# A change to a kernel

A Trainium2 kernel in raw Bass. Each change is traced through the code before it is run; then its result is given, and at the end why.

## The inputs

The reference program's inputs, by name, type and shape:

~~~text
L0_attn_x: float32 [4, 1024, 128]
L0_attn_w_qkv: float32 [128, 384]
L0_attn_b_qkv: float32 [384]
L0_attn_w_out: float32 [128, 128]
L0_attn_b_out: float32 [128]
L0_ffn_gate_w: float32 [16, 128]
L0_ffn_gate_bias: float32 [16]
L0_ffn_Wg: float32 [16, 64, 128]
L0_ffn_Wu: float32 [16, 64, 128]
L0_ffn_Wd: float32 [16, 128, 64]
L0_ffn_Ws_g: float32 [128, 128]
L0_ffn_Ws_u: float32 [128, 128]
L0_ffn_Ws_d: float32 [128, 128]
~~~

## The kernel

This version passes the check below. Parts that the changes do not touch are left out, as marked.

~~~python
from contextlib import ExitStack
import concourse.bass as bass
from concourse import mybir
F32 = mybir.dt.float32
F32R = mybir.dt.float32r
F16 = mybir.dt.float16
BF16 = mybir.dt.bfloat16
ALU = mybir.AluOpType
ACT = mybir.ActivationFunctionType
AX_X = mybir.AxisListType.X
P = 128
B, S, D = 4, 1024, 128
H, HD = 16, 8
HG = H // 4
HEADS = (1, 2, 3, 0)
GLOBAL = HG - 1
WINDOW = 32
BLK = 32
NBLK = S // BLK
CH = 512
NCH = S // CH
TPC = CH // P
NT = S // P
BPC = CH // BLK
LOC = CH // (2 * BLK)
E, TOPK, NGRP, TOPG = 16, 4, 4, 2
I = 64
EP = E // 2
NUP = EP + 1
ROUTE_SCALE = 2.5
LN_EPS = 1e-5
Q_SCALE = float(HD) ** -0.5
QTR = 256
ATT, EXP = (0, 1, 2), (3, 4, 5)
ACC, Y = 6, 7
BANKS = 8
LAG_PV = 4
LAG_DOWN = 3
NPROB = 6
NHID = 5
NWT = 3
SPLIT_PAIR = 6
MAX_BEFORE = 1
MAX_BEHIND = 2
CTX0 = 26
CTX1 = 38
ROUTE_PARTS = 7
C32 = {"ident": 128, "vmask": HG * BLK, "eye32": BLK, "onerow": 1, "lower": NGRP * NGRP, "win": 2 * BLK, "win0": 2 * BLK}
C16 = {"q_a": HG * P, "q_b": HG * P, "k_a": HG * P, "k_b": HG * P, "negmax": P, "eye": P}
CBF = {"identb": 128, "win": CH, "win0": CH}
def fields(sizes):
    at, out = 0, {}
    for name, n in sizes.items():
        out[name] = (at, at + n)
        at += n
    return out, at
def global_tiles():
    return [(j, c, max(BLK * j, CH * c), CH * (c + 1) - max(BLK * j, CH * c))
            for c in range(NCH) for j in range(BPC * (c + 1))]
def global_max_tiles():
    return [(j, c, min(CH, BLK * (j + 1) - CH * c)) for j in range(NBLK) for c in range(j // BPC + 1)]
GT, GM = global_tiles(), global_max_tiles()
CUT = BPC
SCORES = [NBLK // LOC] * (HG - 1) + [len(GT)]
SCORES_BEFORE = [sum(SCORES[:g]) for g in range(HG + 1)]
MAXES = [NBLK // LOC] * (HG - 1) + [len(GM)]
COST = {"up": 1920, "down": 860, "q": 640, "k": 2688, "v": 350, "vn": 860, "qsel": 516, "ksel": 516,
        "qfull": 600, "score": 500, "max": 510, "pv": 180, "proj": 2580, "outT": 365, "xT": 430, "gate": 2580,
        "cwT": 602, "route": 1120, "stats": 2500, "ln": 1500, "pads": 1560, "kpads": 1105, "ctx": 1300,
        "norm": 2000, "weights": 1200}
COLUMN = {"score": 0.54, "max": 0.9, "pv": 2.7}
PAUSES = {"pads": 10, "maxdone": 2500, "global0": 2500, "global1": 2500, "xT": 450, "q": 1547, "qk": 2600,
          "route": 450, "cwT": 1116, "out": 2, "z": 1750, "experts": 3, "second": 3, "routing": 3, "values": 3,
          "rest": 1275, "ctx": 5, "early": 2486}
def pause(name):
    return ("pause", PAUSES[name])
def cost(s):
    kind = s[0]
    if kind == "pause":
        return s[1]
    if kind in COLUMN and s[1] == GLOBAL:
        return 60 + (GM if kind == "max" else GT)[s[2]][-1] * COLUMN[kind]
    return COST.get(kind, 0)
def merged(a, b):
    at_a, at_b = sum(map(cost, a)) or 1, sum(map(cost, b)) or 1
    out, i, done_a, done_b = [], 0, 0, 0
    for step in a:
        while i < len(b) and (done_b + cost(b[i]) / 2) / at_b <= done_a / at_a:
            done_b += cost(b[i])
            out.append(b[i])
            i += 1
        out.append(step)
        done_a += cost(step)
    return out + b[i:]
WEIGHT_TILES = [("weights", kind, lo, min(lo + 4, NUP)) for kind in range(3) for lo in range(0, NUP, 4)]
def prepare_steps():
    return ([("xT", 0), ("xT", 1), pause("xT"), ("gate",)]
            + merged([pause("q"), ("q", 0), ("k", 0), ("q", 1), ("k", 1), pause("qk")] + heads_ready(0) + [pause("route")],
                     [pause("routing")] + [("route", i) for i in range(ROUTE_PARTS)]))
def value_steps():
    return [step for c in range(NCH) for step in [("vn", c)] + [("v", c, i) for i in range(4)]]
def heads_ready(g):
    maxes = [("max", g, n) for n in range(MAXES[g])]
    half = CUT if g == GLOBAL else MAXES[g] // 2
    return ([("qsel", g, c) for c in range(NCH)] + [("ksel", g, c) for c in range(NCH)] + [("pads", g), pause("pads")]
            + maxes[:half] + [("maxdone", g, 0), ("kpads", g)] + maxes[half:] + [("maxdone", g, 1)])
def operands(g):
    return [("qfull", g, c) for c in range(NCH)]
def run_steps(g, first=0, last=None):
    out, last = [], SCORES[g] if last is None else last
    for n in range(first, last + LAG_PV):
        if n < last:
            out.append(("score", g, n))
        if n >= first + LAG_PV:
            out.append(("pv", g, n - LAG_PV))
    return out
def expert_steps(c):
    out = []
    for t in range(NUP + LAG_DOWN):
        if 1 <= t <= NUP:
            out.append(("times", c, t - 1))
        if t < NUP:
            out.append(("up", c, t))
        if t >= LAG_DOWN:
            out.append(("down", c, t - LAG_DOWN))
    return out
def gate_steps(c):
    return [("z", c), pause("z"), ("z2", c)]
FIRST_EXPERTS = expert_steps(0) + gate_steps(0)
SPLIT = FIRST_EXPERTS.index(("up", 0, SPLIT_PAIR))
def output_steps():
    return [("ctx", 1, 0), pause("ctx"), ("ctx", 1, 1), ("proj", 0), ("mul", 0), ("proj", 1), ("mul", 1), ("outT", 0), ("outT", 1)]
def batch_steps(more):
    local = operands(0) + ([("stats",)] if more else [])
    for g in range(GLOBAL - 1):
        if more and g == 1:
            local += [("ln", 0), ("ln", 1)]
        local += merged(run_steps(g), heads_ready(g + 1) + [pause("maxdone")] + operands(g + 1)) + [("norm", g, 0)]
    ready = heads_ready(GLOBAL)
    cut = ready.index(("kpads", GLOBAL)) + 1
    local += merged(run_steps(GLOBAL - 1), ready[:cut] + [pause("global0")]) + [("norm", GLOBAL - 1, 0)]
    local += ready[cut:cut + MAX_BEFORE] + [("qfull", GLOBAL, 0)] + ready[cut + MAX_BEFORE:cut + MAX_BEFORE + MAX_BEHIND]
    local += merged(run_steps(GLOBAL, 0, CUT), ready[cut + MAX_BEFORE + MAX_BEHIND:] + [pause("global1"), ("qfull", GLOBAL, 1)])
    rest = run_steps(GLOBAL, CUT) + [("norm", GLOBAL, 1)]
    rest[CTX0:CTX0] = [("ctx", 0, 0)]
    rest[CTX1:CTX1] = [("ctx", 0, 1)]
    rest = [("norm", GLOBAL, 0), pause("rest")] + rest
    before = merged(local, FIRST_EXPERTS[SPLIT:] + [pause("second")] + expert_steps(1) + gate_steps(1))
    if more:
        return (before + merged(rest, prepare_steps() + [pause("cwT")] + [("cwT", c) for c in range(NCH)])
                + merged([pause("out")] + output_steps() + [pause("values")] + value_steps(), [pause("experts")] + FIRST_EXPERTS[:SPLIT]))
    out = output_steps()
    early = [("proj", 0), ("mul", 0), ("outT", 0)]
    return before + merged(rest, [pause("early")] + early) + [s for s in out if s not in early]
class Section:
    def __init__(self, steps):
        self.steps, self.place = steps, {}
        self.fills, self.empties = [0] * BANKS, [0] * BANKS
        turns = {ATT: 0, EXP: 0}
        for s in steps:
# ... lines 161 to 165 left out
                self.add(("acc", s[1], 0), ACC, 0)
            if s == ("pv", GLOBAL, CUT):
                self.add(("acc", GLOBAL, 1), Y, 0)
            if s[0] in ("pv", "down", "norm", "z", "z2", "ln", "stats", "pads", "kpads", "maxdone", "ctx", "route", "times",
                        "mul", "setup", "fill", "ones", "pause"):
                continue
            ahead = s[0] in ("qsel", "ksel", "max") and s[1] == 0
            ring = EXP if s[0] in ("up", "weights", "xT", "q", "k", "gate") or ahead else ATT
            parts = [s] if s[0] != "up" else [s + (x,) for x in ("weight", "gate", "up") if x != "weight" or s[2] < EP]
            for part in parts:
                self.add(part, ring[turns[ring] % len(ring)], 1)
                turns[ring] += 1
    def add(self, tile, bank, signalled):
        self.place[tile] = (bank, self.fills[bank], self.empties[bank])
        self.fills[bank] += signalled
        self.empties[bank] += 1
FIRST = Section([("stats",), ("fill", 0), ("ln", 0), ("ln", 1), ("setup",), ("small",)]
                + merged(prepare_steps(), [("fill", 1)] + WEIGHT_TILES) + [("vbias",), ("ones",)]
                + [("cwT", c) for c in range(NCH)] + merged(value_steps(), FIRST_EXPERTS[:SPLIT]))
BODY = Section(batch_steps(True))
LAST = Section(batch_steps(False))
class At:
    def __init__(self, section, b):
        self.section, self.b, self.steps = section, b, section.steps
        self.next = 0 if section is FIRST else b + 1
    def of(self, step):
        return self.next if step in FIRST_EXPERTS[:SPLIT] else self.b
    def bank(self, tile):
        return self.section.place[tile][0]
    def filled(self, tile):
        bank, fills, _ = self.section.place[tile]
        if self.section is FIRST:
            return fills + 1
        return self.b * BODY.fills[bank] + (FIRST.fills[bank] + fills + 1)
    def free(self, tile):
        bank, _, empties = self.section.place[tile]
        if self.section is FIRST:
            return empties + 1
        return self.b * BODY.empties[bank] + (FIRST.empties[bank] + empties + 1)
    def taken(self, tile):
        return self.free(tile) + 1
def build(nc, x, w_qkv, b_qkv, w_out, b_out, gate_w, gate_bias, Wg, Wu, Wd, Ws_g, Ws_u, Ws_d,
          c32, c16, out):
    with ExitStack() as ctx:
        def sb(name, shape, dt=F32):
            return ctx.enter_context(nc.sbuf_tensor(name, shape, dt))
        def sem(name):
            return ctx.enter_context(nc.semaphore(name))
        banks = [ctx.enter_context(nc.psum_tensor(f"bank{i}", [P, CH], F32)) for i in range(BANKS)]
# ... lines 215 to 218 left out
        def const32(name):
            return k32[:, f32at[name][0]:f32at[name][1]]
        def const16(name, g=0):
            return k16[:, f16at[name][0] + g * P:f16at[name][0] + (g + 1) * P]
        def constbf(name):
            return kbf[:, bfat[name][0]:bfat[name][1]]
        ident = const32("ident")
# ... lines 226 to 248 left out
        xres = sb("xres", [P, NT, D])
# ... lines 250 to 255 left out
        xT = sb("xT", [P, S])
        xh = sb("xh", [P, S], F32R)
        xl = sb("xl", [P, S], F32R)
        qkh = sb("qkh", [P, 2, S], F16)
        qkl = sb("qkl", [P, 2, S], F16)
        vbd = sb("vbd", [P, NBLK, HG, 2 * BLK])
        qtmp = sb("qtmp", [P, S], F16)
        qpad = sb("qpad", [P, NBLK, 4, BLK], F16)
        qall = sb("qall", [P, 2, S], F16)
        kall = sb("kall", [P, 2, S], F16)
        kpad = sb("kpad", [P, 2, NBLK, 4, BLK], F16)
        mxp = sb("mxp", [P, 2, NBLK])
        maxd = sb("maxd", [P, NBLK, BLK], F16)
        prob = stage[:].rearrange("p k t m -> p (k t m)")[:, 0:NPROB * CH].rearrange("p (n q) -> p n q", n=NPROB)
        ctxT = sb("ctxT", [P, S])
        denT = sb("denT", [P, S])
        sT = sb("sT", [P, S])
        qkf = sT[:].rearrange("p (w q) -> p w q", w=2)
        z = sb("z", [P, S])
# ... lines 275 to 297 left out
        emptied = [sem(f"bank{i}_emptied") for i in range(BANKS)]
# ... lines 299 to 311 left out
        xres_loaded = sem("xres_loaded")
# ... lines 313 to 316 left out
        xl_ready = sem("xl_ready")
        lo_ready = sem("lo_ready")
        cw_ready = sem("cw_ready")
        qpad_ready = sem("qpad_ready")
        kpad_ready = sem("kpad_ready")
        max_ready = sem("max_ready")
        maxd_ready = sem("maxd_ready")
        pv_done = sem("pv_done")
        down_done = sem("down_done")
        tz_ready = sem("tz_ready")
        z2_ready = sem("z2_ready")
        ctx_ready = sem("ctx_ready")
        hid_ready = sem("hid_ready")
        tanh_ready = sem("tanh_ready")
        o_ready = sem("o_ready")
        stored = [sem(f"stored{c}") for c in range(NCH)]
        x_v = x.rearrange("b (t p) d -> b p t d", p=P)
        out_v = out.rearrange("b (t p) d -> b p t d", p=P)
        def chunk(c):
            return slice(CH * c, CH * (c + 1))
        def sections(eng, walk):
            walk(At(FIRST, 0))
            with eng.Fori(0, B - 1) as b:
                walk(At(BODY, b))
            walk(At(LAST, B - 1))
        def all_taken(eng, at, tiles, own=None):
            last = {at.bank(tile): tile for tile in tiles}
            for bank, tile in last.items():
                if bank != own:
                    eng.wait_ge(emptied[bank], at.taken(tile))
        block = ctx.enter_context(nc.Block())
        @block.sync
        def _(sp):
            sp.dma_start(xin[:], x_v[0]).then_inc(x_loaded, 16)
            sp.dma_start(wqkv[:], w_qkv).then_inc(wqkv_loaded, 16)
            for k, (w, ws) in enumerate(((Wg, Ws_g), (Wu, Ws_u))):
                sp.dma_start(stage[:, k, 0:EP, :], w.rearrange("(t e) i h -> (e i) t h", e=2)).then_inc(weights_loaded[k], 16)
                sp.dma_start(stage[:, k, EP, :], ws).then_inc(weights_loaded[k], 16)
            sp.dma_start(k16[:], c16).then_inc(k16_loaded, 16)
            sp.dma_start(stage[:, 2, 0:EP, :].rearrange("h t (e i) -> h (t e) i", e=2),
                         Wd.rearrange("e h i -> h e i")).then_inc(weights_loaded[2], 16)
            sp.dma_start(stage[:, 2, EP, :], Ws_d).then_inc(weights_loaded[2], 16)
            def of_batch(v, b):
                return v[b] if isinstance(b, int) else v[bass.ds(b, 1)].rearrange("a p t d -> p (a t) d")
            def batch(at):
                b = at.b
                if at.section is BODY:
                    sp.wait_ge(xl_ready, NCH * b + NCH)
                    sp.dma_start(xin[:], of_batch(x_v, b + 1)).then_inc(x_loaded, 16)
                for c in range(NCH):
                    sp.wait_ge(stored[c], 16 * b + 16)
                sp.dma_start(xres[:], of_batch(x_v, b)).then_inc(xres_loaded, 16)
                for c in range(NCH):
                    sp.wait_ge(emptied[at.bank(("outT", c))], at.taken(("outT", c)))
                    sp.dma_start(of_batch(out_v, b)[:, TPC * c:TPC * (c + 1), :], xres[:, TPC * c:TPC * (c + 1), :])\
                        .then_inc(stored[c], 16)
            with sp.Fori(0, B - 1) as b:
                batch(At(BODY, b))
            batch(At(LAST, B - 1))
            for c in range(NCH):
                sp.wait_ge(stored[c], 16 * (B + 1))
        @block.tensor
        def _(pe):
            def fill(at, tile):
                pe.wait_ge(emptied[at.bank(tile)], at.free(tile))
                return banks[at.bank(tile)]
            def done(at, tile, ins):
                ins.then_inc(filled[at.bank(tile)], 1)
            def parts3(ps, w_hi, w_lo, x_hi, x_lo):
                pe.matmul(ps[:], w_hi, x_hi, start=True, stop=False)
                pe.matmul(ps[:], w_lo, x_hi, start=False, stop=False)
                return pe.matmul(ps[:], w_hi, x_lo, start=False, stop=True)
            def walk(at):
                b, opened = at.b, set()
                for s in at.steps:
# ... lines 392 to 426 left out
                    elif kind == "vn":
                        c = s[1]
                        pe.wait_ge(emptied[at.bank(("xT", c))], at.taken(("xT", c)))
                        ps = fill(at, s)
                        for i in range(TPC):
# ... lines 432 to 434 left out
                    elif kind == "v":
                        c, i = s[1], s[2]
                        if i == 0:
                            pe.wait_ge(emptied[at.bank(("vn", c))], at.taken(("vn", c)))
                        ps = fill(at, s)
                        pe.matmul(ps[:], repeat[:, i, :], vn_hi[:], start=True, stop=False)
                        done(at, s, pe.matmul(ps[:], repeat[:, i, :], vn_lo[:], start=False, stop=True))
                    elif kind == "gate":
                        tiles = [("xT", i) for i in range(NCH)] + ([("small",)] if at.section is FIRST else [])
# ... lines 444 to 450 left out
                        c = s[1]
                        pe.wait_ge(cw_ready, at.next + 1)
                        ps = fill(at, s)
                        for i in range(TPC):
                            ins = pe.transpose(ps[0:E, P * i:P * (i + 1)], cw[:, TPC * c + i, :], ident)
                        done(at, s, ins)
                    elif kind in ("qsel", "ksel", "qfull"):
                        g, c = s[1], s[2]
                        of = b if g else at.next
                        w = 1 if kind == "ksel" else 0
                        if at.section is FIRST and c == 0 and kind == "qsel":
                            pe.wait_ge(k16_loaded, 16)
                        if g == 0 and c == 0 and kind == "qsel":
                            pe.wait_ge(lo_ready, of * 2 * NCH + 2 * NCH)
                        if kind == "qfull":
                            pe.wait_ge(maxd_ready, b * HG * NCH + (g * NCH + c + 1))
                        ps = fill(at, s)
                        if kind == "qfull":
                            pe.matmul(ps[:], const16("eye"), qtmp[:, chunk(c)], start=True, stop=False)
                            ins = pe.matmul(ps[:], const16("negmax"), maxd[:, BPC * c:BPC * (c + 1), :],
                                            start=False, stop=True)
                        else:
                            n = "qk"[w]
                            pe.matmul(ps[:], const16(n + "_a", g), qkh[:, w, chunk(c)], start=True, stop=False)
                            ins = pe.matmul(ps[:], const16(n + "_b", g), qkl[:, w, chunk(c)], start=False, stop=True)
                        done(at, s, ins)
                    elif kind == "max":
                        g, n = s[1], s[2]
                        of = b if g else at.next
                        if n == 0:
                            if at.section is FIRST:
                                pe.wait_ge(consts_ready, 1)
                            pe.wait_ge(qpad_ready, of * HG + (g + 1))
                            all_taken(pe, at, [("ksel", g, i) for i in range(NCH)], at.bank(s))
                        ps = fill(at, s)
# ... lines 486 to 501 left out
                                                kall[:, g % 2, lo:lo + cols], start=False, stop=(i == LOC - 1),
                                                skip_group_check=True)
                        done(at, s, ins)
                    elif kind == "score":
                        g, n = s[1], s[2]
                        if n == 0 and g != GLOBAL:
                            all_taken(pe, at, [("qfull", g, i) for i in range(NCH)], at.bank(s))
                        elif g == GLOBAL and n in (0, CUT):
                            all_taken(pe, at, [("qfull", g, int(n == CUT))], at.bank(s))
                        if n == 0:
                            pe.wait_ge(kpad_ready, b * HG + (g + 1))
                        ps = fill(at, s)
                        if g == GLOBAL:
                            j, c, q0, cols = GT[n]
                            diag = q0 == BLK * j
# ... lines 517 to 531 left out
                    elif kind == "pv":
# ... lines 533 to 540 left out
                        tile = ("score", g, n)
                        pe.wait_ge(emptied[at.bank(tile)], at.taken(tile))
                        pieces = []
                        if g == GLOBAL:
# ... lines 545 to 602 left out
        def _(act):
# ... lines 604 to 609 left out
            def walk(at):
                b = at.b
                for s in at.steps:
# ... lines 613 to 641 left out
                    if kind == "up":
# ... lines 643 to 645 left out
                        gate, weight = s + ("gate",), s + ("weight",)
                        act.wait_ge(filled[at.bank(gate)], at.filled(gate))
                        if i >= NHID:
                            act.wait_ge(down_done, of * NCH * NUP + (i - NHID + 1))
                        act.activation(hid[:, i % NHID, :], banks[at.bank(gate)][:], ACT.Tanh, scale=0.5).then_inc(tanh_ready, 1)
                        if t < EP:
                            iw = EP * c + t
# ... lines 653 to 655 left out
                            act.activation(wrow[:, iw % NWT, :], banks[at.bank(weight)][:], ACT.Copy)\
                                .then_inc(emptied[at.bank(weight)], 1)
                        continue
                    if kind == "z":
                        c = s[1]
                        act.wait_ge(emptied[Y], at.taken(("z", c)))
                        act.activation(tz[:], z[:, chunk(c)], ACT.Tanh, scale=0.5).then_inc(tz_ready, 1)
                        continue
                    if kind == "norm":
                        g, c = s[1], s[2]
                        done = SCORES_BEFORE[g] + CUT if g == GLOBAL and c == 0 else SCORES_BEFORE[g + 1]
                        act.wait_ge(pv_done, b * SCORES_BEFORE[HG] + done)
                        acc, heads = banks[at.bank(("acc", g, c))], slice(32 * HEADS[g], 32 * HEADS[g] + 32)
                        for u in range(2):
                            for part, to in enumerate((ctxT, denT)):
# ... lines 671 to 674 left out
                                else:
                                    ins = act.activation(to[heads, :].rearrange("p (v u q) -> p u v q", u=2, q=QTR)[:, u],
                                                         acc[r:r + 32, :].rearrange("p (v q) -> p v q", q=QTR), ACT.Copy)
                        ins.then_inc(emptied[at.bank(("acc", g, c))], 1)
                        continue
                    if kind in ("vn", "cwT"):
                        act.wait_ge(filled[at.bank(s)], at.filled(s))
                        if kind == "vn":
                            act.activation(vn_hi[:], banks[at.bank(s)][:], ACT.Copy).then_inc(vn_hi_ready, 1)
                        else:
                            act.activation(cwT[0:E, chunk(s[1])], banks[at.bank(s)][0:E, :], ACT.Copy).then_inc(cw_hi_ready, 1)
                        continue
                    if kind not in ("xT", "q", "k", "gate", "qsel", "ksel", "qfull", "score", "proj"):
                        continue
                    ps, freed = banks[at.bank(s)], emptied[at.bank(s)]
                    act.wait_ge(filled[at.bank(s)], at.filled(s))
                    if kind == "q" and at.section is FIRST and s[1] == 0:
                        act.wait_ge(emptied[at.bank(("small",))], at.taken(("small",)))
                    if kind == "xT":
                        act.activation(xT[:, chunk(s[1])], ps[:], ACT.Copy).then_inc(freed, 1)
                    elif kind in ("q", "k"):
                        w, c = "qk".index(kind), s[1]
# ... lines 697 to 699 left out
                        act.activation(qkf[:, w, :], ps[:], ACT.Identity, bias=bias, scale=scale)
                        act.activation(qkh[:, w, chunk(c)], ps[:], ACT.Identity, bias=bias, scale=scale).then_inc(freed, 1)
                    elif kind == "gate":
                        act.activation(th[:].rearrange("p t e -> p (t e)"), ps[:, 0:NT * E], ACT.Tanh, scale=0.5)\
                            .then_inc(freed, 1)
                    elif kind == "qsel":
                        act.activation(qtmp[:, chunk(s[2])], ps[:], ACT.Copy).then_inc(freed, 1)
                    elif kind == "ksel":
                        act.activation(kall[:, s[1] % 2, chunk(s[2])], ps[:], ACT.Identity, bias=const32("onerow"))\
                            .then_inc(freed, 1)
                    elif kind == "qfull":
                        act.activation(qall[:, s[1] % 2, chunk(s[2])], ps[:], ACT.Copy).then_inc(freed, 1)
                    elif kind == "score":
                        g, n = s[1], s[2]
                        t = SCORES_BEFORE[g] + n
                        cols = GT[n][3] if g == GLOBAL else CH
                        if t >= NPROB:
                            act.wait_ge(pv_done, b * SCORES_BEFORE[HG] + (t - NPROB + 1))
                        act.activation(prob[:, t % NPROB, 0:cols], ps[:, 0:cols], ACT.Exp).then_inc(freed, 1)
                    elif kind == "proj":
                        act.activation(sT[:, chunk(s[1])], ps[:], ACT.Identity, bias=bs[:], scale=0.5).then_inc(freed, 1)
            sections(act, walk)
        @block.vector
        def _(dve):
            def credits():
                for r in emptied:
                    dve.sem_inc(r, 1)
                for st in stored:
                    dve.sem_inc(st, 16)
                dve.memset(ones_row[:], 1.0).then_inc(small_ready, 1)
                dve.memset(qpad[:], 0.0)
            def setup():
                dve.wait_ge(wqkv_loaded, 16)
                dve.tensor_copy(wqk_hi[:], wqkv[:, 0:2 * D])
                dve.drain()
                dve.tensor_tensor(wqk_lo[:], wqkv[:, 0:2 * D], wqk_hi[:].bitcast(F32), ALU.subtract)\
                    .then_inc(small_ready, 1)
            def tt(out_, a, b_, op):
                return dve.tensor_tensor(out_, a, b_, op)
            def ts(out_, a, s1, s2, op0, op1=None):
                return dve.tensor_scalar(out_, a, s1, s2, op0, op1) if op1 else dve.tensor_scalar(out_, a, s1, s2, op0)
            def routing(part):
                def over(a, shape, axis):
                    return a.unsqueeze(axis).broadcast_to(shape)
                NG = [P, NT, NGRP, NGRP]
# ... lines 745 to 817 left out
                elif part == 6:
# ... lines 819 to 821 left out
                    dve.scalar_tensor_tensor(out=cw[:], in0=msk[:], scalar=ROUTE_SCALE, in1=over(wsum[:], [P, NT, E], 2),
                                             op0=ALU.mult, op1=ALU.mult).then_inc(cw_ready, 1)
            def walk(at):
                b = at.b
                if at.section is FIRST:
                    credits()
                for s in at.steps:
# ... lines 829 to 853 left out
                    elif kind == "xT":
                        dve.wait_ge(emptied[at.bank(s)], at.taken(s))
                        dve.tensor_copy(xh[:, chunk(s[1])], xT[:, chunk(s[1])]).then_inc(xh_ready, 1)
                    elif kind == "pads":
                        g = s[1]
                        all_taken(dve, at, [("qsel", g, i) for i in range(NCH)])
                        for h in range(4):
                            r = slice(32 * h, 32 * h + 32)
                            ins = dve.tensor_copy(qpad[r, :, h, :], qtmp[r, :].rearrange("p (j q) -> p j q", q=BLK))
                        ins.then_inc(qpad_ready, 1)
                    elif kind in ("maxdone", "kpads"):
                        g = s[1]
                        if kind == "maxdone":
                            if g != GLOBAL or s[2] == 0:
                                continue
                            dve.drain()
                            tt(mxp[:, 0, BPC:NBLK], mxp[:, 0, BPC:NBLK], mxp[:, 1, BPC:NBLK], ALU.max).then_inc(max_ready, 1)
                            continue
                        all_taken(dve, at, [("ksel", g, i) for i in range(NCH)])
# ... lines 873 to 883 left out
                    elif kind == "route":
                        if s[1] == 0:
                            dve.wait_ge(emptied[at.bank(("gate",))], at.taken(("gate",)))
                        routing(s[1])
                    elif kind == "ctx":
                        c, q = s[1], CH * s[1] + QTR * s[2]
                        sums = ("acc", GLOBAL, c)
                        dve.wait_ge(emptied[at.bank(sums)], at.taken(sums))
                        dve.reciprocal(denT[:, q:q + QTR], denT[:, q:q + QTR]).then_inc(rec_ready, 1)
                    elif kind == "z":
                        c = s[1]
                        of = at.of(s)
                        dve.wait_ge(down_done, of * NCH * NUP + NUP * (c + 1))
                        tt(z[:, chunk(c)], xT[:, chunk(c)], banks[Y][:], ALU.add).then_inc(emptied[Y], 1)
                    elif kind == "z2":
                        c = s[1]
                        dve.wait_ge(tz_ready, at.of(s) * NCH + (c + 1))
                        dve.scalar_tensor_tensor(out=z[:, chunk(c)], in0=tz[:], scalar=1.0, in1=z[:, chunk(c)],
                                                 op0=ALU.add, op1=ALU.mult).then_inc(z2_ready, 1)
                    elif kind == "up":
                        i = NUP * s[1] + s[2]
# ... lines 905 to 919 left out
                    elif kind in ("weights", "small", "vbias", "vn", "v", "cwT", "max", "outT"):
# ... lines 921 to 941 left out
                        elif kind == "cwT":
                            c = s[1]
                            dve.wait_ge(cw_hi_ready, at.next * NCH + c + 1)
                            tt(cwT[32:32 + E, chunk(c)], ps[0:E, :], cwT[0:E, chunk(c)].bitcast(F32), ALU.subtract).then_inc(freed, 1)
                        elif kind == "max":
                            g, n = s[1], s[2]
# ... lines 948 to 950 left out
                            else:
                                ins = dve.tensor_reduce(mxp[:, 0, LOC * n:LOC * (n + 1)],
                                                        ps[:].rearrange("p (j q) -> p j q", q=2 * BLK), AX_X, ALU.max)
                            ins.then_inc(freed, 1)
                        elif kind == "outT":
                            c = s[1]
                            dve.wait_ge(xres_loaded, b * 16 + 16)
                            tt(xres[:, TPC * c:TPC * (c + 1), :], xres[:, TPC * c:TPC * (c + 1), :],
                               ps[:].rearrange("p (t d) -> p t d", d=D), ALU.add).then_inc(freed, 1)
            sections(dve, walk)
        @block.gpsimd
        def _(pool):
            def walk(at):
                b = at.b
                if at.section is FIRST:
                    pool.memset(half[:], -0.5)
                    pool.memset(pre[:], 0.0)
                    pool.memset(k96, 0.0).then_inc(fills_ready, 1)
                    pool.drain()
                for s in at.steps:
                    kind = s[0]
                    if kind == "stats":
                        pool.wait_ge(var_ready, at.next + 1)
                        pool.tensor_tensor(y0[:], ve[:], half[:], ALU.pow).then_inc(pow_ready, 1)
                    elif kind == "xT":
                        c = s[1]
                        pool.wait_ge(xh_ready, at.next * NCH + (c + 1))
                        pool.tensor_tensor(xl[:, chunk(c)], xT[:, chunk(c)], xh[:, chunk(c)].bitcast(F32), ALU.subtract)\
                            .then_inc(xl_ready, 1)
                    elif kind in ("q", "k"):
                        w, c = "qk".index(kind), s[1]
                        pool.wait_ge(emptied[at.bank(s)], at.taken(s))
                        pool.tensor_tensor(qkl[:, w, chunk(c)], qkf[:, w, :], qkh[:, w, chunk(c)], ALU.subtract)\
                            .then_inc(lo_ready, 1)
                    elif kind == "maxdone":
                        g, c = s[1], s[2]
                        if g == GLOBAL and c == 1:
                            pool.wait_ge(max_ready, b + 1)
                        else:
                            tile = ("max", g, CUT - 1 if g == GLOBAL else MAXES[g] // 2 * (c + 1) - 1)
                            pool.wait_ge(emptied[at.bank(tile)], at.taken(tile))
                        blocks = slice(BPC * c, BPC * (c + 1))
                        pool.tensor_tensor(maxd[:, blocks, :], mxp[:, 0, blocks].unsqueeze(2).broadcast_to([P, BPC, BLK]),
                                           const32("eye32").unsqueeze(1).broadcast_to([P, BPC, BLK]), ALU.mult)\
                            .then_inc(maxd_ready, 1)
                    elif kind == "times" and s[2] < EP:
                        c, t = s[1], s[2]
                        up, weight = ("up", c, t, "up"), ("up", c, t, "weight")
                        i, iw = NUP * c + t, EP * c + t
                        pool.wait_ge(emptied[at.bank(weight)], at.taken(weight))
                        pool.wait_ge(emptied[at.bank(up)], at.taken(up))
                        pool.tensor_tensor(hid[:, i % NHID, :], hid[:, i % NHID, :], wrow[:, iw % NWT, :], ALU.mult)\
                            .then_inc(hid_ready, 1)
                    elif kind == "ctx":
                        q = CH * s[1] + QTR * s[2]
                        pool.wait_ge(rec_ready, b * 2 * NCH + (2 * s[1] + s[2] + 1))
                        pool.tensor_tensor(ctxT[:, q:q + QTR], ctxT[:, q:q + QTR], denT[:, q:q + QTR], ALU.mult)\
                            .then_inc(ctx_ready, 1)
                    elif kind == "mul":
                        c = s[1]
                        pool.wait_ge(z2_ready, b * NCH + (c + 1))
                        pool.wait_ge(emptied[at.bank(("proj", c))], at.taken(("proj", c)))
                        pool.tensor_tensor(sT[:, chunk(c)], sT[:, chunk(c)], z[:, chunk(c)], ALU.mult).then_inc(o_ready, 1)
            sections(pool, walk)
_INS = ["L0_attn_x", "L0_attn_w_qkv", "L0_attn_b_qkv", "L0_attn_w_out", "L0_attn_b_out", "L0_ffn_gate_w",
        "L0_ffn_gate_bias", "L0_ffn_Wg", "L0_ffn_Wu", "L0_ffn_Wd", "L0_ffn_Ws_g", "L0_ffn_Ws_u", "L0_ffn_Ws_d"]
_OUTS = [((B, S, D), "float32")]
def constants():
# ... lines 1019 to 1021 left out
    f32 = {
        "ident": rows == cols,
        "vmask": np.tile(head == np.arange(BLK)[None, :] // HD, (1, HG)),
# ... lines 1025 to 1027 left out
    f32 |= {
        "lower": np.tile((np.arange(NGRP)[None, :] < np.arange(NGRP)[:, None]).reshape(1, -1), (P, 1)),
    }
    feature_head, dim = rows // HD, rows % HD
    def select(g, groups):
        out = np.zeros((P, P), bool)
        for part in groups:
            out |= cols == (feature_head - 4 * g) * BLK + part * HD + dim
        return out & (feature_head // 4 == g)
# ... lines 1037 to 1041 left out
    inside = (c >= r) & (c <= r + WINDOW)
    f32 |= {"win": np.where(inside, 0.0, -1e30), "win0": np.where(inside & (c >= BLK), 0.0, -1e30)}
    def packed(parts, sizes, dtype):
        return np.concatenate([np.asarray(parts[n]).astype(dtype) for n in sizes], 1)
    return {"c32": packed(f32, C32, np.float32),
            "c16": packed(f16, C16, np.float16)}
def kernel(**inputs):
# ... lines 1049 to 1054 left out
    for name, a in [(n, _np.ascontiguousarray(inputs[n])) for n in _INS] + list(constants().items()):
        arrays[f"in_{name}_dram"] = a
        args.append(nc.dram_tensor(f"in_{name}_dram", a.shape, _mybir.dt.from_np(a.dtype), kind="ExternalInput").ap())
    for i, (shape, dtype) in enumerate(_OUTS):
        dt = _mybir.dt.from_np(_np.dtype(dtype))
        args.append(nc.dram_tensor(f"out_{i}_dram", shape, dt, kind="ExternalOutput").ap())
# ... lines 1061 to 1065 left out
~~~

## The check

Each version is built for the chip and then run in the instruction-level simulator with its race detector on. The run must end, and the outputs must be finite and agree with the reference within bounds. A version can fail by a data race, a semaphore race, a deadlock, NaN or inf, wrong values, a read of memory that it has not written, or a refusal by the build. The simulator fills memory that was never written with NaN and refuses most reads of bytes that still belong to an earlier tile. The race detector takes semaphore waits and drains, with what follows from them, as order. Queue order serves between TensorE's matmuls and transposes, except in the row-tile case below; on another engine it does not order a compute instruction's write after an earlier compute instruction's read, whatever the distance. It also counts as data races, when nothing orders them, two engines on one PSUM bank and 32-partition quadrant, reads included; two matmuls from different row tiles of one tiling mode into one bank and quadrant; and two Pool instructions in which different Q7 cores both read or both write the same 16 partitions, the cores being counted from each operand's start partition. A wait on an engine's compute instruction covers its earlier compute instructions. Most reads of SBUF or PSUM bytes last written under another tensor's name are refused, padding included.

## Change 1, to the kernel above

~~~diff
--- before.py
+++ after.py
@@ -46,7 +46,7 @@
 CTX1 = 38
 ROUTE_PARTS = 7
 C32 = {"ident": 128, "vmask": HG * BLK, "eye32": BLK, "onerow": 1, "lower": NGRP * NGRP, "win": 2 * BLK, "win0": 2 * BLK}
-C16 = {"q_a": HG * P, "q_b": HG * P, "k_a": HG * P, "k_b": HG * P, "negmax": P, "eye": P}
+C16 = {"q_a": HG * P, "q_b": HG * P, "k_a": HG * P, "k_b": HG * P}
 CBF = {"identb": 128, "win": CH, "win0": CH}
 def fields(sizes):
     at, out = 0, {}
@@ -65,7 +65,7 @@
 SCORES_BEFORE = [sum(SCORES[:g]) for g in range(HG + 1)]
 MAXES = [NBLK // LOC] * (HG - 1) + [len(GM)]
 COST = {"up": 1920, "down": 860, "q": 640, "k": 2688, "v": 350, "vn": 860, "qsel": 516, "ksel": 516,
-        "qfull": 600, "score": 500, "max": 510, "pv": 180, "proj": 2580, "outT": 365, "xT": 430, "gate": 2580,
+        "mxT": 300, "score": 500, "max": 510, "pv": 180, "proj": 2580, "outT": 365, "xT": 430, "gate": 2580,
         "cwT": 602, "route": 1120, "stats": 2500, "ln": 1500, "pads": 1560, "kpads": 1105, "ctx": 1300,
         "norm": 2000, "weights": 1200}
 COLUMN = {"score": 0.54, "max": 0.9, "pv": 2.7}
@@ -95,7 +95,7 @@
 WEIGHT_TILES = [("weights", kind, lo, min(lo + 4, NUP)) for kind in range(3) for lo in range(0, NUP, 4)]
 def prepare_steps():
     return ([("xT", 0), ("xT", 1), pause("xT"), ("gate",)]
-            + merged([pause("q"), ("q", 0), ("k", 0), ("q", 1), ("k", 1), pause("qk")] + heads_ready(0) + [pause("route")],
+            + merged([pause("q"), ("q", 0), ("k", 0), ("q", 1), ("k", 1), pause("qk")] + heads_ready(0) + [pause("route")] + operands(0),
                      [pause("routing")] + [("route", i) for i in range(ROUTE_PARTS)]))
 def value_steps():
     return [step for c in range(NCH) for step in [("vn", c)] + [("v", c, i) for i in range(4)]]
@@ -105,7 +105,7 @@
     return ([("qsel", g, c) for c in range(NCH)] + [("ksel", g, c) for c in range(NCH)] + [("pads", g), pause("pads")]
             + maxes[:half] + [("maxdone", g, 0), ("kpads", g)] + maxes[half:] + [("maxdone", g, 1)])
 def operands(g):
-    return [("qfull", g, c) for c in range(NCH)]
+    return [("mxT", g, c) for c in range(NCH)]
 def run_steps(g, first=0, last=None):
     out, last = [], SCORES[g] if last is None else last
     for n in range(first, last + LAG_PV):
@@ -131,7 +131,7 @@
 def output_steps():
     return [("ctx", 1, 0), pause("ctx"), ("ctx", 1, 1), ("proj", 0), ("mul", 0), ("proj", 1), ("mul", 1), ("outT", 0), ("outT", 1)]
 def batch_steps(more):
-    local = operands(0) + ([("stats",)] if more else [])
+    local = [("stats",)] if more else []
     for g in range(GLOBAL - 1):
         if more and g == 1:
             local += [("ln", 0), ("ln", 1)]
@@ -139,8 +139,8 @@
     ready = heads_ready(GLOBAL)
     cut = ready.index(("kpads", GLOBAL)) + 1
     local += merged(run_steps(GLOBAL - 1), ready[:cut] + [pause("global0")]) + [("norm", GLOBAL - 1, 0)]
-    local += ready[cut:cut + MAX_BEFORE] + [("qfull", GLOBAL, 0)] + ready[cut + MAX_BEFORE:cut + MAX_BEFORE + MAX_BEHIND]
-    local += merged(run_steps(GLOBAL, 0, CUT), ready[cut + MAX_BEFORE + MAX_BEHIND:] + [pause("global1"), ("qfull", GLOBAL, 1)])
+    local += ready[cut:cut + MAX_BEFORE] + [("mxT", GLOBAL, 0)] + ready[cut + MAX_BEFORE:cut + MAX_BEFORE + MAX_BEHIND]
+    local += merged(run_steps(GLOBAL, 0, CUT), ready[cut + MAX_BEFORE + MAX_BEHIND:] + [pause("global1"), ("mxT", GLOBAL, 1)])
     rest = run_steps(GLOBAL, CUT) + [("norm", GLOBAL, 1)]
     rest[CTX0:CTX0] = [("ctx", 0, 0)]
     rest[CTX1:CTX1] = [("ctx", 0, 1)]
@@ -169,7 +169,7 @@
             if s[0] in ("pv", "down", "norm", "z", "z2", "ln", "stats", "pads", "kpads", "maxdone", "ctx", "route", "times",
                         "mul", "setup", "fill", "ones", "pause"):
                 continue
-            ahead = s[0] in ("qsel", "ksel", "max") and s[1] == 0
+            ahead = s[0] in ("qsel", "ksel", "max", "mxT") and s[1] == 0
             ring = EXP if s[0] in ("up", "weights", "xT", "q", "k", "gate") or ahead else ATT
             parts = [s] if s[0] != "up" else [s + (x,) for x in ("weight", "gate", "up") if x != "weight" or s[2] < EP]
             for part in parts:
@@ -259,13 +259,12 @@
         qkh = sb("qkh", [P, 2, S], F16)
         qkl = sb("qkl", [P, 2, S], F16)
         vbd = sb("vbd", [P, NBLK, HG, 2 * BLK])
-        qtmp = sb("qtmp", [P, S], F16)
         qpad = sb("qpad", [P, NBLK, 4, BLK], F16)
         qall = sb("qall", [P, 2, S], F16)
         kall = sb("kall", [P, 2, S], F16)
         kpad = sb("kpad", [P, 2, NBLK, 4, BLK], F16)
         mxp = sb("mxp", [P, 2, NBLK])
-        maxd = sb("maxd", [P, NBLK, BLK], F16)
+        mxT = sb("mxT", [BPC, NCH, P], F16)
         prob = stage[:].rearrange("p k t m -> p (k t m)")[:, 0:NPROB * CH].rearrange("p (n q) -> p n q", n=NPROB)
         ctxT = sb("ctxT", [P, S])
         denT = sb("denT", [P, S])
@@ -320,7 +319,7 @@
         qpad_ready = sem("qpad_ready")
         kpad_ready = sem("kpad_ready")
         max_ready = sem("max_ready")
-        maxd_ready = sem("maxd_ready")
+        neg_loaded = [sem(f"neg{c}_loaded") for c in range(NCH)]
         pv_done = sem("pv_done")
         down_done = sem("down_done")
         tz_ready = sem("tz_ready")
@@ -358,21 +357,29 @@
             sp.dma_start(stage[:, 2, EP, :], Ws_d).then_inc(weights_loaded[2], 16)
             def of_batch(v, b):
                 return v[b] if isinstance(b, int) else v[bass.ds(b, 1)].rearrange("a p t d -> p (a t) d")
-            def batch(at):
+            def walk(at):
                 b = at.b
                 if at.section is BODY:
                     sp.wait_ge(xl_ready, NCH * b + NCH)
                     sp.dma_start(xin[:], of_batch(x_v, b + 1)).then_inc(x_loaded, 16)
-                for c in range(NCH):
-                    sp.wait_ge(stored[c], 16 * b + 16)
-                sp.dma_start(xres[:], of_batch(x_v, b)).then_inc(xres_loaded, 16)
-                for c in range(NCH):
-                    sp.wait_ge(emptied[at.bank(("outT", c))], at.taken(("outT", c)))
-                    sp.dma_start(of_batch(out_v, b)[:, TPC * c:TPC * (c + 1), :], xres[:, TPC * c:TPC * (c + 1), :])\
-                        .then_inc(stored[c], 16)
-            with sp.Fori(0, B - 1) as b:
-                batch(At(BODY, b))
-            batch(At(LAST, B - 1))
+                if at.section is not FIRST:
+                    for c in range(NCH):
+                        sp.wait_ge(stored[c], 16 * b + 16)
+                    sp.dma_start(xres[:], of_batch(x_v, b)).then_inc(xres_loaded, 16)
+                for s in at.steps:
+                    if s[0] == "mxT":
+                        g, c = s[1], s[2]
+                        sp.wait_ge(emptied[at.bank(s)], at.taken(s))
+                        for h in range(4):
+                            row = qall[32 * h + 3 * HD:32 * h + 3 * HD + 1, g % 2, chunk(c)]
+                            sp.dma_start(row.rearrange("a (j r) -> a j r", r=BLK),
+                                         mxT[:, c, BLK * h:BLK * (h + 1)].unsqueeze(0)).then_inc(neg_loaded[c], 16)
+                    elif s[0] == "outT":
+                        c = s[1]
+                        sp.wait_ge(emptied[at.bank(s)], at.taken(s))
+                        sp.dma_start(of_batch(out_v, b)[:, TPC * c:TPC * (c + 1), :], xres[:, TPC * c:TPC * (c + 1), :])\
+                            .then_inc(stored[c], 16)
+            sections(sp, walk)
             for c in range(NCH):
                 sp.wait_ge(stored[c], 16 * (B + 1))
         @block.tensor
@@ -454,7 +461,7 @@
                         for i in range(TPC):
                             ins = pe.transpose(ps[0:E, P * i:P * (i + 1)], cw[:, TPC * c + i, :], ident)
                         done(at, s, ins)
-                    elif kind in ("qsel", "ksel", "qfull"):
+                    elif kind in ("qsel", "ksel"):
                         g, c = s[1], s[2]
                         of = b if g else at.next
                         w = 1 if kind == "ksel" else 0
@@ -462,18 +469,19 @@
                             pe.wait_ge(k16_loaded, 16)
                         if g == 0 and c == 0 and kind == "qsel":
                             pe.wait_ge(lo_ready, of * 2 * NCH + 2 * NCH)
-                        if kind == "qfull":
-                            pe.wait_ge(maxd_ready, b * HG * NCH + (g * NCH + c + 1))
-                        ps = fill(at, s)
-                        if kind == "qfull":
-                            pe.matmul(ps[:], const16("eye"), qtmp[:, chunk(c)], start=True, stop=False)
-                            ins = pe.matmul(ps[:], const16("negmax"), maxd[:, BPC * c:BPC * (c + 1), :],
-                                            start=False, stop=True)
+                        ps = fill(at, s)
+                        n = "qk"[w]
+                        pe.matmul(ps[:], const16(n + "_a", g), qkh[:, w, chunk(c)], start=True, stop=False)
+                        done(at, s, pe.matmul(ps[:], const16(n + "_b", g), qkl[:, w, chunk(c)], start=False, stop=True))
+                    elif kind == "mxT":
+                        g, c = s[1], s[2]
+                        if g == GLOBAL and c == 1:
+                            pe.wait_ge(max_ready, b + 1)
                         else:
-                            n = "qk"[w]
-                            pe.matmul(ps[:], const16(n + "_a", g), qkh[:, w, chunk(c)], start=True, stop=False)
-                            ins = pe.matmul(ps[:], const16(n + "_b", g), qkl[:, w, chunk(c)], start=False, stop=True)
-                        done(at, s, ins)
+                            tile = ("max", g, CUT - 1 if g == GLOBAL else MAXES[g] // 2 * (c + 1) - 1)
+                            pe.wait_ge(emptied[at.bank(tile)], at.taken(tile))
+                        ps = fill(at, s)
+                        done(at, s, pe.transpose(ps[0:BPC, 0:P], mxp[:, 0, BPC * c:BPC * (c + 1)], ident))
                     elif kind == "max":
                         g, n = s[1], s[2]
                         of = b if g else at.next
@@ -505,9 +513,10 @@
                     elif kind == "score":
                         g, n = s[1], s[2]
                         if n == 0 and g != GLOBAL:
-                            all_taken(pe, at, [("qfull", g, i) for i in range(NCH)], at.bank(s))
+                            for c in range(NCH):
+                                pe.wait_ge(neg_loaded[c], b * HG * 64 + (64 * g + 64))
                         elif g == GLOBAL and n in (0, CUT):
-                            all_taken(pe, at, [("qfull", g, int(n == CUT))], at.bank(s))
+                            pe.wait_ge(neg_loaded[int(n == CUT)], b * HG * 64 + (64 * g + 64))
                         if n == 0:
                             pe.wait_ge(kpad_ready, b * HG + (g + 1))
                         ps = fill(at, s)
@@ -684,7 +693,7 @@
                         else:
                             act.activation(cwT[0:E, chunk(s[1])], banks[at.bank(s)][0:E, :], ACT.Copy).then_inc(cw_hi_ready, 1)
                         continue
-                    if kind not in ("xT", "q", "k", "gate", "qsel", "ksel", "qfull", "score", "proj"):
+                    if kind not in ("xT", "q", "k", "gate", "qsel", "ksel", "mxT", "score", "proj"):
                         continue
                     ps, freed = banks[at.bank(s)], emptied[at.bank(s)]
                     act.wait_ge(filled[at.bank(s)], at.filled(s))
@@ -703,12 +712,12 @@
                         act.activation(th[:].rearrange("p t e -> p (t e)"), ps[:, 0:NT * E], ACT.Tanh, scale=0.5)\
                             .then_inc(freed, 1)
                     elif kind == "qsel":
-                        act.activation(qtmp[:, chunk(s[2])], ps[:], ACT.Copy).then_inc(freed, 1)
+                        act.activation(qall[:, s[1] % 2, chunk(s[2])], ps[:], ACT.Copy).then_inc(freed, 1)
                     elif kind == "ksel":
                         act.activation(kall[:, s[1] % 2, chunk(s[2])], ps[:], ACT.Identity, bias=const32("onerow"))\
                             .then_inc(freed, 1)
-                    elif kind == "qfull":
-                        act.activation(qall[:, s[1] % 2, chunk(s[2])], ps[:], ACT.Copy).then_inc(freed, 1)
+                    elif kind == "mxT":
+                        act.activation(mxT[:, s[2], :], ps[0:BPC, 0:P], ACT.Copy, scale=-1.0).then_inc(freed, 1)
                     elif kind == "score":
                         g, n = s[1], s[2]
                         t = SCORES_BEFORE[g] + n
@@ -859,7 +868,7 @@
                         all_taken(dve, at, [("qsel", g, i) for i in range(NCH)])
                         for h in range(4):
                             r = slice(32 * h, 32 * h + 32)
-                            ins = dve.tensor_copy(qpad[r, :, h, :], qtmp[r, :].rearrange("p (j q) -> p j q", q=BLK))
+                            ins = dve.tensor_copy(qpad[r, :, h, :], qall[r, g % 2, :].rearrange("p (j q) -> p j q", q=BLK))
                         ins.then_inc(qpad_ready, 1)
                     elif kind in ("maxdone", "kpads"):
                         g = s[1]
@@ -982,17 +991,6 @@
                         pool.wait_ge(emptied[at.bank(s)], at.taken(s))
                         pool.tensor_tensor(qkl[:, w, chunk(c)], qkf[:, w, :], qkh[:, w, chunk(c)], ALU.subtract)\
                             .then_inc(lo_ready, 1)
-                    elif kind == "maxdone":
-                        g, c = s[1], s[2]
-                        if g == GLOBAL and c == 1:
-                            pool.wait_ge(max_ready, b + 1)
-                        else:
-                            tile = ("max", g, CUT - 1 if g == GLOBAL else MAXES[g] // 2 * (c + 1) - 1)
-                            pool.wait_ge(emptied[at.bank(tile)], at.taken(tile))
-                        blocks = slice(BPC * c, BPC * (c + 1))
-                        pool.tensor_tensor(maxd[:, blocks, :], mxp[:, 0, blocks].unsqueeze(2).broadcast_to([P, BPC, BLK]),
-                                           const32("eye32").unsqueeze(1).broadcast_to([P, BPC, BLK]), ALU.mult)\
-                            .then_inc(maxd_ready, 1)
                     elif kind == "times" and s[2] < EP:
                         c, t = s[1], s[2]
                         up, weight = ("up", c, t, "up"), ("up", c, t, "weight")
~~~

### Trace

1. The diff in order.
 - `C16` loses `negmax` and `eye`.
 - `COST` swaps `qfull` for `mxT`. `prepare_steps` gains `operands(0)`, `operands` yields `("mxT", g, c)`, and `batch_steps` drops `operands(0)` and renames the GLOBAL ones. `Section` puts `mxT` of group 0 on ring EXP.
 - SBUF: `qtmp` and `maxd` go; `mxT` [16, 2, 128] F16 arrives. Semaphore `maxd_ready` goes; `neg_loaded[0..1]` arrive.
 - SP walks all three sections and sends `mxT` by four DMAs per tile into `qall`.
 - PE: the `qfull` matmuls go, a transpose of `mxp` arrives, and `score` waits on `neg_loaded`.
 - ACT: `qsel` writes `qall`, and `mxT` copies PSUM with scale -1.
 - DVE `pads` reads `qall`. Pool loses `maxdone`.

2. Values. `mxp[:, 0, 16c:16c+16]` is [128, 16]; the transpose gives `ps[0:16, 0:128]`, all F32 with `ident`, one bank. ACT writes `mxT[j, c, 32h+r]` = minus the max of query r, head h, block j. The DMA for head h reads 16 x 32 elements and writes partition 32h+24 at columns 512c + 32j + r. That is query order. F16 rounding of the max stays as in `maxd`. Whether row 24 is where `onerow` holds its 1 depends on `constants`, whose lines are left out; `select` places parts of width HD, so 3*HD is the first row of the fourth part.

3. Operand legality. PE reads SBUF and writes PSUM; ACT reads PSUM and writes SBUF; the DMA is F16 SBUF to F16 SBUF on SP with no cast. `mxT[...].unsqueeze(0)` is [1, 16, 32], so the dim that steps partitions is no longer first. The Trainium skill (DMA: Bandwidth & Descriptors) warns that an SBUF DMA pattern whose non-leading dim steps partitions mis-addresses. Here the leading dim has count 1, and whether it is dropped on lowering is not printed. If kept and modelled that way, the read would run along partition 0 past the 512-byte row. This stays open as a risk.

4. Does the max pass see a clean row 24? `pads` copies `qall[r, g % 2, :]` after `all_taken` on both `qsel`. The DMA of that group comes after pads -> `qpad_ready` -> PE max -> DVE `emptied` -> PE transpose -> ACT -> SP's `emptied` wait. So `qpad` gets the value `qsel` wrote, as it did from `qtmp`.

5. Are `qsel` data and the DMA row in place before scores? SP waits `at.taken(mxT)`, an ACT increment later than `qsel` and `ksel` on ACT, so the row write follows the whole-tile write. PE waits `neg_loaded[c] >= 256b + 64g + 64`. For b=0: g=0 needs 64, supplied in FIRST by 4*16; g=1 needs 128; g=3 needs 256. For b=1, g=0: 320, supplied by BODY 0's `prepare_steps`. In LAST, b=3, g=3 needs 1024; 16 tiles per c times 64 is 1024. The counts agree. GLOBAL n=0 waits c=0 only and its tiles 0..15 have c=0; n=16 waits c=1.

6. Can increments of different groups meet one wait? `mxT(g+1, c)` on PE lies behind `score(g, 0)`, which waited for both. SP issues only after ACT emptied that tile. For the batch turn, `mxT(0, c)` is at the tail of `prepare_steps`, while `score(3, 16)` follows only `norm` and a 1275 pause in `rest`; the proportional merge puts the score first. All four DMAs of one tile are needed for the total, so no partial value suffices.

7. Reuse of `qall`. `qsel(g+1)` writes slot (g+1)%2, read by scores g-1. ACT waited `filled` on the last score of g-1 before that step. The DMA write of g-1 is also covered, since PE waited for it before those scores. Group 0 of the next batch takes slot 0 while GLOBAL reads slot 1; group 2 has finished. During GLOBAL tiles 0..15 the DMA writes chunk 1 only, while scores read chunk 0.

8. Reuse of `mxT`. ACT's write for (g+1, c) waits PE's transpose, which follows PE's wait for (g, c)'s DMAs. At the batch turn step 6 gives the same order.

9. `mxp`. For a local group PE waits `max` tile 1 for c=0 and tile 3 for c=1 (MAXES is 4); DVE's later increment covers earlier reductions. For GLOBAL c=0 it waits tile 15, and `GM[0:16]` is j=0..15. For c=1 it waits `max_ready >= b+1`, one increment per batch. The next group's DVE writes wait `filled` of a later PE matmul, covering the transpose read. GLOBAL tiles from 16 write columns 16..31, apart from the columns c=0 reads.

10. PSUM rings. `mxT` is one part: PE fills once, ACT frees once, matching `add(..., 1)`. PE waits `free`, ACT waits `filled`. `continue` kinds do not include it, and the ACT filter names it. No two engines share the bank unordered.

11. Deadlock? SP in FIRST meets only `mxT(0, 0)` and `mxT(0, 1)`; BODY then loads `xin` and `xres`, then `mxT` of groups 1, 2, 3, next 0, then `outT`. Each wait points at the same or an earlier step of the common list. `stored[c]` waits have the credit for b=0. LAST has no `mxT` of group 0 and its score needs none as a tile. The final wait `16*(B+1)` is unchanged.

12. Removed waits. `score` lost `all_taken` on `qfull`; step 5 replaces it through SP. Pool's lost `maxdone` ordered only `maxd`. Printed uses of `qtmp`, `maxd`, `negmax` and `eye` are all gone; left-out lines cannot be judged. `Copy` with an immediate scale fits the instruction's affine form; the Trainium skill (ScalarE: Activation LUTs) gives scale as an ordinary input.

13. Weighing: no printed access lacks an order and every count closes. The riskiest new access is the four row DMAs into `qall`; `pe.wait_ge(neg_loaded[c], ...)` and SP's `emptied` wait close its ordering, while the size-1 leading dim of its source remains the main doubt, with the row number behind it. The forecast is a pass.

Verdict before the run: it passes the check (chance of passing: 69 in 100).

### Result

The version was refused by the build.

~~~text
ValueError: I-62: neuron-cc cannot compile the DMA traced at kernel.py:375. Its source access pattern on mxT is [[1, 1], [256, 16], [1, 32]] ([step, count] in elements, after Bass reshaped it to match the other side), starting at element 0. Dim 0 has a step of 1, but dim 0 on SB visits partitions, which are 256 elements apart in this tensor. To stay inside one partition, make that partition dim 0 with a count of 1 and put the steps in later dims, for example tile[p : p + 1, :].rearrange("o (a b) -> o a b", b=...). To visit several partitions, step a multiple of 256 elements, or issue one DMA for each step of dim 0.
  line 1060, in kernel: r = _run(nc, [arrays], core_ids=[0])
~~~

## Trying a fix

Step 3 found it: `.unsqueeze(0)` puts the count-1 dim first, so in `[[1, 1], [256, 16], [1, 32]]` the 256-element partition step of `mxT` sits in dim 1. One DMA per block keeps both sides legal.

~~~diff
--- before.py
+++ after.py
@@ -372,7 +372,9 @@
                         sp.wait_ge(emptied[at.bank(s)], at.taken(s))
                         for h in range(4):
-                            row = qall[32 * h + 3 * HD:32 * h + 3 * HD + 1, g % 2, chunk(c)]
-                            sp.dma_start(row.rearrange("a (j r) -> a j r", r=BLK),
-                                         mxT[:, c, BLK * h:BLK * (h + 1)].unsqueeze(0)).then_inc(neg_loaded[c], 16)
+                            p = 32 * h + 3 * HD
+                            for j in range(BPC):
+                                lo = CH * c + BLK * j
+                                sp.dma_start(qall[p:p + 1, g % 2, lo:lo + BLK],
+                                             mxT[j:j + 1, c, BLK * h:BLK * (h + 1)]).then_inc(neg_loaded[c], 16)
                     elif s[0] == "outT":
                         c = s[1]
@@ -515,7 +517,7 @@
                         if n == 0 and g != GLOBAL:
                             for c in range(NCH):
-                                pe.wait_ge(neg_loaded[c], b * HG * 64 + (64 * g + 64))
+                                pe.wait_ge(neg_loaded[c], b * HG * 1024 + (1024 * g + 1024))
                         elif g == GLOBAL and n in (0, CUT):
-                            pe.wait_ge(neg_loaded[int(n == CUT)], b * HG * 64 + (64 * g + 64))
+                            pe.wait_ge(neg_loaded[int(n == CUT)], b * HG * 1024 + (1024 * g + 1024))
                         if n == 0:
                             pe.wait_ge(kpad_ready, b * HG + (g + 1))
~~~

Each DMA now moves 32 elements from one partition of `mxT` to one partition of `qall`, with equal shapes and the partition in dim 0. A tile issues 4 * 16 DMAs and adds 1024, which both score waits now count; the last total is 16384. Ordering is unchanged. The risks are that large semaphore count, the many small DMAs, and faults in row placement or ordering that the build refusal hid. Chance of passing: 66 in 100.

The patched version passed the check.

The run confirms that one-partition operands on both sides build and that counts of 1024 per tile close the waits; the patched version was not run on a chip. The patch cures the fault but gives up the four DMAs per tile for 64. The run does not prove that one DMA per block is needed: the message also allows several partitions through dim 0. That row 24 of each head is the right row rests on left-out lines of `constants`; only the passing run bears on it.

## Why change 1 failed

The message's own rule decides the case: dim 0 of an SBUF pattern visits partitions, whatever its count. The Trainium skill's page on DMA agrees that the partition is taken from dim 0 only; it describes such patterns as building, apart from the plain transposed form, while this build refused. Before the change no DMA carried the maxima: `maxd` and the `negmax` matmul brought them into `qall`.

On a chip. The build refuses this version, so no program exists and nothing reaches a chip.

The trace in hindsight. Step 3 reached the right line and weighed it wrongly. It wrote that "the dim that steps partitions is no longer first", then left open whether the leading count of 1 "is dropped on lowering", and step 13 still forecast a pass. Nothing printed supports such a drop, and the rule that step 3 itself cited made the operand unsound before the run.

Step 6 has a smaller fault. It says that the proportional merge "puts the score first" for `score(3, 16)` against the next batch's `mxT`, but it sums no costs. The patched version keeps that order of steps and passed, so the claim did no damage, though it was not shown. The figures in step 5, 64 per group and chunk and 1024 at the end, hold for four DMAs per tile; the patched version has 1024 and 16384. The `max` tiles 1 and 3 of step 9 stand.

To carry over. When a DMA's SBUF side is reshaped to match the other side, write out its [step, count] list and check that dim 0 still steps whole partitions and that no later dim does. An `unsqueeze(0)` on a slice spanning several partitions moves that walk out of dim 0, and a count of 1 in front does not excuse it.
